# A change to a kernel

A Trainium2 kernel in raw Bass. Each change is traced through the code before it is run; then its result is given, and at the end why.

## The inputs

From the reference program:

~~~python
kernel_name = 'mk_adj_preln_d2_adj_r2_bd4ff5'
~~~

The reference program's inputs, by name, type and shape:

~~~text
x: float32 [16, 512, 128]
adj: float32 [512, 512]
L0_gnn_Wg0: float32 [128, 128]
L0_gnn_bg0: float32 [128]
L0_gnn_Wg1: float32 [128, 128]
L0_gnn_bg1: float32 [128]
L0_gnn_Wih: float32 [4, 512, 128]
L0_gnn_Whh: float32 [4, 512, 128]
L0_gnn_bih: float32 [4, 512]
L0_gnn_bhh: float32 [4, 512]
L1_gnn_W1: float32 [256, 128]
L1_gnn_b1: float32 [256]
L1_gnn_g1: float32 [256]
L1_gnn_be1: float32 [256]
L1_gnn_W2: float32 [128, 256]
L1_gnn_b2: float32 [128]
L1_gnn_g2: float32 [128]
L1_gnn_be2: float32 [128]
~~~

## The kernel

This version passes the check below. Parts that the changes do not touch are left out, as marked.

~~~python
import concourse.bass as bass
from concourse import mybir
from contextlib import ExitStack
F32 = mybir.dt.float32
F32R = mybir.dt.float32r
ALU = mybir.AluOpType
ACT = mybir.ActivationFunctionType
AX = mybir.AxisListType
EPS = 1e-5
P = 128
CHUNKS = 4
T = CHUNKS * P
BATCHES = 16
PER_ROUND = 4
ROUNDS = BATCHES // PER_ROUND
HALVES = 2
MAX_SKIP = 4
CHAINS = 2
SUBS = PER_ROUND // CHAINS
I_GATE, F_GATE, G_GATE, O_GATE = range(4)
STEPS = [(1, 0, 0, 1), (1, 0, 1, 1)] + [(p, s, 0, 2) for p in range(2, MAX_SKIP + 1) for s in range(p)]
ORDER = ([(chain, s) for chain in range(CHAINS) for s in range(SUBS)]
         + [(chain, s) for s in range(SUBS, len(STEPS)) for chain in range(CHAINS)])
N_SLOTS = ROUNDS * len(ORDER)
TURNS = [(r, chain, *STEPS[s]) for r in range(ROUNDS) for chain, s in ORDER]
N_TURNS = len(TURNS)
def tile_of(g):
    return g % CHAINS
def gates_of(step):
    return (I_GATE, G_GATE, O_GATE) if step == 0 else (F_GATE, I_GATE, G_GATE, O_GATE)
GATES_BEFORE, LATER_BEFORE, FIRST_BEFORE = [0], [0], [0]
# ... lines 32 to 35 left out
N_GATES = GATES_BEFORE[-1]
STEP_AT, CLASS_AT, LATER_CLASS_AT, PREV, LAST, EVEN_AT, STATES_AT = {}, {}, {}, {}, {}, {}, {}
# ... lines 38 to 51 left out
N_STEPS = len(STEP_AT)
N_CLASSES = len(CLASS_AT)
N_LATER_CLASSES = len(LATER_CLASS_AT)
N_FIRST = FIRST_BEFORE[-1]
GATE_BANKS = 6
LATE = BATCHES - PER_ROUND
SPILLED = BATCHES - 2 * PER_ROUND
END_ORDER = list(range(SPILLED, LATE)) + list(range(SPILLED)) + list(range(LATE, BATCHES))
DVE_HALVES = ((0, 0),)
ACT_HALVES = ((0, 1), (3, 1), (5, 1), (8, 1), (11, 1), (14, 1))
POOL_HALVES = tuple((k, half) for k in range(BATCHES) for half in range(HALVES)
                    if (k, half) not in DVE_HALVES + ACT_HALVES)
def halves_to(halves, k):
    return sum(j <= k for j, _ in halves)
AGG0, LIN0, LIN1, AGG1 = range(4)
EARLY = PER_ROUND
PRE_POS = {"stats": (-5, 4, 7, 13), "norm": (-2, 6, 10, 16),
           AGG0: (0, 8, 13, 18), LIN0: (1, 10, 14, 19), LIN1: (2, 11, 15, 20), AGG1: (4, 12, 17, 21)}
POST_POS = {"turn": (0, 1, 2, 3), "agg": (6, 9, 14, 19), "hid0": (7, 10, 16, 20), "hid1": (8, 11, 17, 21),
            "norm": (5, 7, 12, 17), "stats": (3, 5, 9, 15)}
IN_PROLOGUE = [(kind, EARLY + b) for kind, spots in PRE_POS.items() for b in range(PER_ROUND) if spots[b] < 0]
PRE_AFTER = [[(kind, n) for kind, spots in PRE_POS.items() for n in range(EARLY, BATCHES)
              if len(ORDER) * (n // PER_ROUND - 1) + spots[n % PER_ROUND] == slot] for slot in range(N_SLOTS)]
POST_AFTER = [[(kind, n) for kind, spots in POST_POS.items() for n in range(LATE)
               if len(ORDER) * (n // PER_ROUND + 1) + spots[n % PER_ROUND] == slot] for slot in range(N_SLOTS)]
DEG_SUM, DEG_TOKENS, DEG_POW, DINV_DIAG, DINV_ROWS = 3, 3, 4, 5, 7
HAT_CHUNK = (8, 11, 14, 17)
SPLITS = (AGG0, LIN0, LIN1, AGG1, "turn", "agg")
def batch_of(r, chain, sub):
    return PER_ROUND * r + SUBS * chain + sub
def class_count(r, chain, p):
    return CLASS_AT[(r, chain, 1, SUBS - 1) if p == 2 else (r, chain, p, 0)]
def build(nc, x, adj, Wg0, bg0, Wg1, bg1, Wih, Whh, bih, bhh, W1, b1, g1, be1, W2, b2, g2, be2, out):
    x_rows = x.rearrange("b (p c) d -> b p (c d)", c=CHUNKS)
    out_rows = out.rearrange("b (p c) d -> b p (c d)", c=CHUNKS)
    z_dram = nc.dram_tensor("z_spill", (SPILLED, P, HALVES * T), F32).ap()
    x1_dram = nc.dram_tensor("x1_spill", (LATE, P, T), F32).ap()
    whole = ExitStack()
    main = ExitStack()
    with whole:
        def sb(name, shape, dt=F32, ctx=whole):
            return ctx.enter_context(nc.sbuf_tensor(name, shape, dt))
        def pair(name, shape, ctx=whole):
            return [sb(f"{name}_{part}", shape, F32R, ctx) for part in ("hi", "lo")]
        def sem(name):
            return whole.enter_context(nc.semaphore(name))
# ... lines 98 to 100 left out
        minus_half, minus_one, eps = (sb(n, [P, CHUNKS]) for n in ("minus_half", "minus_one", "eps"))
        vec_rows = sb("vec_rows", [26, P])
        bhh_rows = sb("bhh_rows", [16, P])
        vec = sb("vec", [P, 26])
        gate_bias = sb("gate_bias", [P, 16])
        V_B1, V_G1, V_BE1, V_B2, V_G2, V_BE2 = 16, 18, 20, 22, 23, 24
        bias_rows = sb("bias_rows", [P, 2, P])
        wg0 = pair("wg0", [P, P])
        wg1 = pair("wg1", [P, P])
        bg0_row = sb("bg0_row", [P, P], F32R)
        rowsum_row = sb("rowsum_row", [P, T], F32R)
        bg1_row = sb("bg1_row", [P, T], F32R)
# ... lines 113 to 134 left out
        x_pre = sb("x_pre", [P, 2, T], F32, main)
# ... lines 136 to 156 left out
        wg_raw = h32_flat[:, 2 * T:2 * T + 2 * P].rearrange("p (a d) -> p a d", a=2)
        hat_t = z_ring[:, 0, 0:T]
        deg_fix = y_post[:, :].rearrange("p (c q) -> p c q", c=CHUNKS)
        gate_ps = [whole.enter_context(nc.psum_tensor(f"gate_ps{i}", [P, T], F32)) for i in range(GATE_BANKS)]
        pre_ps = whole.enter_context(nc.psum_tensor("pre_ps", [P, T], F32))
        post_ps = whole.enter_context(nc.psum_tensor("post_ps", [P, T], F32))
        def f32(ap):
            return ap.bitcast(F32)
        consts_ready = sem("consts_ready")
        adj_in, small_in, wlin_in = sem("adj_in"), sem("small_in"), sem("wlin_in")
        wih_in = [sem(f"wih_in{p}") for p in range(MAX_SKIP)]
        whh_in = [sem(f"whh_in{p}") for p in range(MAX_SKIP - 1)]
        setup_mm, setup_hi, setup_lo = sem("setup_mm"), sem("setup_hi"), sem("setup_lo")
        vec_ready, rows_hi, rows_ready = sem("vec_ready"), sem("rows_hi"), sem("rows_ready")
        wg_hi, wg_ready = sem("wg_hi"), sem("wg_ready")
        fix_part, fix_ready, deg_mm, deg_part, deg_ready = (
            sem("fix_part"), sem("fix_ready"), sem("deg_mm"), sem("deg_part"), sem("deg_ready"))
# ... lines 174 to 180 left out
        xpre_in = [sem(f"xpre_in{i}") for i in range(2)]
        pre_stats, pre_y, pre_nhi, pre_nlo = (sem(f"pre_{n}") for n in ("stats", "y", "nhi", "nlo"))
        pre_mm, pre_hi, pre_lo = sem("pre_mm"), sem("pre_hi"), sem("pre_lo")
# ... lines 184 to 187 left out
        post_stats, post_y, post_nhi, post_nlo = (sem(f"post_{n}") for n in ("stats", "y", "nhi", "nlo"))
# ... lines 189 to 200 left out
        BANKS = ([("adj", c) for c in range(CHUNKS)] + [("rowsum", 0), ("vec", 0)]
                 + [("wih", p) for p in range(MAX_SKIP)] + [("whh", p) for p in range(MAX_SKIP - 1)] + [("wlin", 0)])
        BANK_AT = {kind_i: k for k, kind_i in enumerate(BANKS)}
        PROLOGUE = ([("bank", k) for k in range(CHUNKS)] + [("stats", 0), ("stats", 1), ("bank", CHUNKS), ("rows", 0),
                                                            ("bank", CHUNKS + 1), ("norm", 0), ("norm", 1)])
        for _pair in range(2):
            for _k in range(4):
                PROLOGUE += [(_k, 2 * _pair), (_k, 2 * _pair + 1)]
                if _k in (AGG0, LIN1) and _pair == 0:
                    PROLOGUE += [("stats" if _k == AGG0 else "norm", n) for n in (2, 3)]
                if _k in (AGG0, LIN1) and _pair == 1:
                    PROLOGUE += [(kind, n) for kind, n in IN_PROLOGUE if kind == ("stats" if _k == AGG0 else "norm")]
                if 6 + 4 * _pair + _k < len(BANKS):
                    PROLOGUE.append(("bank", 6 + 4 * _pair + _k))
        def pre_number(n, k):
            return 8 * (n // 2) + 2 * k + n % 2 if n < EARLY else 4 * n + k
        def z_new(n):
            return z_ring[:, n % PER_ROUND, :] if n < LATE else z_back[:, n - PER_ROUND, :]
        def z_end(n):
            return z_back[:, n, :] if n < SPILLED else z_new(n)
        def x1_end(n):
            return x1_back[:, n, :] if n < LATE else x1[:, n % PER_ROUND, :]
        def class_of(chain, q, c):
            count = T // q
            return h32[:, chain, c:count * q:q, :], [part[:, chain, c * SUBS * count:(c + 1) * SUBS * count]
                                                     .rearrange("h (w b) -> h w b", b=SUBS) for part in by_class]
        def pre_parts(k, b, ps, i):
            if k == AGG0:
                return [part[:, :] for part in agg[i]], ps[:, :], ACT.Copy
            if k == LIN0:
                return [part[:, :, :] for part in h1[i]], ps[:, :].rearrange("h (p c) -> h c p", c=CHUNKS), ACT.Relu
            if k == LIN1:
                return [part[:, :, :].rearrange("p c h -> p (c h)") for part in u1[i]], ps[:, :], ACT.Copy
            return ([part[:, b % PER_ROUND, :].rearrange("h (s w) -> h s w", s=2) for part in lstm_in],
                    ps[:, :].rearrange("h (w s) -> h s w", s=2), ACT.Relu)
        block = whole.enter_context(nc.Block())
        @block.gpsimd
        def _(pool):
            nc.gpsimd.memset(ident[:, :], 0.0).then_inc(consts_ready, 1)
            pool.wait_ge(consts_ready, 1)
            nc.gpsimd.affine_select(out=ident[:, :], in_=ident[:, :], compare_op=ALU.not_equal, fill=1.0,
                                    base=0, pattern=[[-1, P]], channel_multiplier=1).then_inc(consts_ready, 1)
            nc.gpsimd.memset(f32(ones_r[:, :]), 1.0)
            for tile, value in ((minus_half, -0.5), (minus_one, -1.0), (eps, EPS)):
                nc.gpsimd.memset(tile[:, :], value)
            nc.gpsimd.memset(f32(bg0_row[:, :]), 0.0)
            nc.gpsimd.memset(f32(bg1_row[:, :]), 0.0)
            nc.gpsimd.memset(f32(rowsum_row[:, :]), 0.0)
            nc.gpsimd.memset(ones_f[:, :], 1.0).then_inc(consts_ready, 1)
            def layer_norm(n, y, src, mv, ln, stats, ready):
                pool.wait_ge(stats, n + 1)
                nc.gpsimd.tensor_tensor(ln[:, 0, :], mv[:, :, 1], eps[:, :], ALU.add)
                nc.gpsimd.tensor_tensor(ln[:, 2, :], mv[:, :, 0], minus_one[:, :], ALU.mult)
                nc.gpsimd.drain()
                nc.gpsimd.tensor_tensor(ln[:, 1, :], ln[:, 0, :], minus_half[:, :], ALU.pow)
                nc.gpsimd.drain()
                for c in range(CHUNKS):
                    last = nc.gpsimd.tensor_scalar(y[:, c * P:(c + 1) * P], src[:, c * P:(c + 1) * P],
                                                   ln[:, 2, c:c + 1], ln[:, 1, c:c + 1], ALU.add, ALU.mult)
                last.then_inc(ready, 1)
            def norm_pre(n):
                layer_norm(n, x_pre[:, n % 2, :], x_pre[:, n % 2, :], mv_pre[n % 2], ln_pre[n % 2], pre_stats, pre_y)
            def norm_post(n, y):
                layer_norm(n, y, x1[:, n % PER_ROUND, :], mv_post[n % 2], ln_post[n % 2], post_stats, post_y)
            for kind, n in PROLOGUE:
                if kind == "stats":
                    norm_pre(n)
            def later_class(r, chain, q, c):
                pool.wait_ge(later_hi, LATER_CLASS_AT[r, chain, q, c])
                states, (hi, lo) = class_of(chain, q, c)
                nc.gpsimd.tensor_tensor(lo, states, f32(hi), ALU.subtract).then_inc(later_lo, 1)
            for slot in range(N_SLOTS):
                r, chain, p, step, sub, nb = TURNS[slot]
# ... lines 274 to 286 left out
            def batch_norm(bn, var, rstd):
                nc.gpsimd.tensor_tensor(bn[:, 3, :], bn[:, 2, :], minus_half[:, 0:bn.shape[2]], ALU.pow)\
                    .then_inc(rstd, 1)
# ... lines 290 to 301 left out
            batch_norm(bn2, bn2_var, bn2_rstd)
            pool.wait_ge(bn2_ready, 1)
            for k, b in enumerate(END_ORDER):
                if k % 3 == 2:
                    zz = z_end(b)
                    nc.gpsimd.tensor_scalar(zz[:, T:2 * T], zz[:, 0:T], bn2[:, 4, 0:1], bn2[:, 5, 0:1],
                                            ALU.mult, ALU.add).then_inc(y_pool, 1)
        @block.sync
        def _(sp):
            sp.dma_start(adj_raw[:, :, :], adj.rearrange("(c p) s -> p c s", p=P)).then_inc(adj_in, 16)
            sp.dma_start(x_pre[:, 0, :], x_rows[0]).then_inc(xpre_in[0], 16)
            sp.dma_start(x_pre[:, 1, :], x_rows[1]).then_inc(xpre_in[1], 16)
            sp.dma_start(vec_rows[0:16, :], bih.rearrange("p (g h) -> (p g) h", g=4)).then_inc(small_in, 16)
            sp.dma_start(bhh_rows[:, :], bhh.rearrange("p (g h) -> (p g) h", g=4)).then_inc(small_in, 16)
            for row, v in ((V_B1, b1), (V_G1, g1), (V_BE1, be1)):
                sp.dma_start(vec_rows[row:row + 2, :], v.rearrange("(a h) -> a h", a=HALVES)).then_inc(small_in, 16)
            for row, v in ((V_B2, b2), (V_G2, g2), (V_BE2, be2), (V_BE2 + 1, be2)):
                sp.dma_start(vec_rows[row:row + 1, :], v.rearrange("(a h) -> a h", a=1)).then_inc(small_in, 16)
            for i, v in enumerate((bg0, bg1)):
                sp.dma_start(bias_rows[:, i, :], v.partition_broadcast(P)).then_inc(small_in, 16)
            for p in range(MAX_SKIP):
                sp.dma_start(wih_raw[:, 4 * p:4 * p + 4, :], Wih[p].rearrange("(g h) d -> h g d", g=4))\
                    .then_inc(wih_in[p], 16)
            for p in range(1, MAX_SKIP):
                sp.dma_start(whh_raw[:, 4 * p:4 * p + 4, :], Whh[p].rearrange("(g h) d -> h g d", g=4))\
                    .then_inc(whh_in[p - 1], 16)
            def load_x_pre(n):
                sp.wait_ge(pre_nlo, n - 1)
                sp.dma_start(x_pre[:, n % 2, :], x_rows[n]).then_inc(xpre_in[n % 2], 16)
            def load_x1(n):
                if n >= PER_ROUND:
                    sp.wait_ge(x1_out[n % PER_ROUND], 16 * (n // PER_ROUND))
                    sp.wait_ge(post_y, n - PER_ROUND + 1)
                sp.dma_start(x1[:, n % PER_ROUND, :], x_rows[n]).then_inc(x1_in[n % PER_ROUND], 16)
            def store_x1(n):
                sp.wait_ge(x1_ready, n + 1)
                sp.dma_start(x1_dram[n], x1[:, n % PER_ROUND, :]).then_inc(x1_out[n % PER_ROUND], 16)
            def spill_z(n):
                sp.wait_ge(z_ready, 2 * n + 2)
                sp.dma_start(z_dram[n], z_new(n)).then_inc(z_out[n % PER_ROUND], 16)
            load_x_pre(2)
            load_x_pre(3)
            for r in range(ROUNDS):
                m, n = PER_ROUND * (r + 1), PER_ROUND * (r - 1)
                if r == 0:
# ... lines 347 to 393 left out
            sp.wait_ge(stored, 16 * BATCHES)
        @block.scalar
        def _(act):
            act.dma_start(wg_raw[:, 0, :], Wg0).then_inc(wlin_in, 16)
            act.dma_start(wg_raw[:, 1, :], Wg1).then_inc(wlin_in, 16)
            act.dma_start(w1_raw, W1.rearrange("(a h) d -> h a d", a=HALVES)).then_inc(wlin_in, 16)
            act.dma_start(w2_raw, W2.rearrange("o (a h) -> o a h", a=HALVES)).then_inc(wlin_in, 16)
            def rows_hi_parts():
                act.wait_ge(wlin_in, 64)
                nc.scalar.activation(wg0[0][:, :], wg_raw[:, 0, :], ACT.Copy)
                nc.scalar.activation(wg1[0][:, :], wg_raw[:, 1, :], ACT.Copy).then_inc(wg_hi, 1)
                act.wait_ge(small_in, 11 * 16)
                act.wait_ge(consts_ready, 3)
                for row in (0, 32, 64):
                    nc.scalar.activation(bg0_row[row:row + 1, :], bias_rows[row:row + 1, 0, :], ACT.Copy)
                for row in (0, 32):
                    for c in range(CHUNKS):
                        last = nc.scalar.activation(bg1_row[row:row + 1, c * P:(c + 1) * P],
                                                    bias_rows[row:row + 1, 1, :], ACT.Copy)
                last.then_inc(rows_hi, 1)
            def bank_hi(k):
                kind, i = BANKS[k]
                act.wait_ge(setup_mm, k + 1)
                ps = gate_ps[k % GATE_BANKS]
                if kind == "adj":
                    last = nc.scalar.activation(adj_t[0][:, i, :], ps[:, :], ACT.Copy)
                elif kind == "vec":
                    last = nc.scalar.activation(vec[:, 0:25], ps[:, 0:25], ACT.Copy)
                elif kind == "rowsum":
                    for row in (0, 32, 64):
                        last = nc.scalar.activation(rowsum_row[row:row + 1, :], ps[row:row + 1, :], ACT.Copy)
                elif kind == "wih":
                    g0 = 0 if i else 1
                    src = ps[:, g0 * P:4 * P]
                    if i:
                        last = nc.scalar.activation(wih[0][:, i, :, :].rearrange("p g h -> p (g h)"), src, ACT.Copy)
                    else:
                        nc.scalar.activation(wih[0][:, 0, I_GATE, :], ps[:, 0:P], ACT.Copy)
                        last = nc.scalar.activation(wih[0][:, 0, G_GATE:, :].rearrange("p g h -> p (g h)"),
                                                    ps[:, G_GATE * P:4 * P], ACT.Copy)
                elif kind == "whh":
                    last = nc.scalar.activation(whh[0][:, i, :, :].rearrange("p g h -> p (g h)"), ps[:, :], ACT.Copy)
                else:
                    nc.scalar.activation(w1[0][:, :, :].rearrange("p a h -> p (a h)"), ps[:, 0:2 * P], ACT.Copy)
                    last = nc.scalar.activation(w2[0][:, :, :].rearrange("p a h -> p (a h)"), ps[:, 2 * P:], ACT.Copy)
                last.then_inc(setup_hi, 1)
            def normed(n, y, dst, ready, done):
                act.wait_ge(ready, n + 1)
                nc.scalar.activation(dst[0][:, :, :].rearrange("p c d -> p (c d)"), y, ACT.Relu).then_inc(done, 1)
            def pre_unit(k, q, b, ps, i):
                act.wait_ge(pre_mm, q + 1)
                dst, src, func = pre_parts(k, b, ps, i)
                nc.scalar.activation(dst[0], src, func).then_inc(pre_hi, 1)
            for kind, i in PROLOGUE:
                if kind == "bank":
                    bank_hi(i)
                elif kind == "rows":
                    rows_hi_parts()
                elif kind == "norm":
                    normed(i, x_pre[:, i % 2, :], nrm[i % 2], pre_y, pre_nhi)
                elif kind != "stats":
                    pre_unit(kind, pre_number(i, kind), i, (pre_ps, post_ps)[i % 2], i % 2)
            def hid_out(n, half, ps):
                act.wait_ge(hid_mm, 2 * n + half + 1)
                if half == 0 and PER_ROUND <= n < LATE:
                    act.wait_ge(z_out[n % PER_ROUND], 16 * (n // PER_ROUND))
                nc.scalar.activation(z_new(n)[:, half * T:(half + 1) * T], ps[:, :], ACT.Identity,
                                     bias=vec[:, V_B1 + half:V_B1 + half + 1]).then_inc(z_ready, 1)
            def agg_out(n, ps, i):
                act.wait_ge(agg_mm, n + 1)
                nc.scalar.activation(agg[i][0][:, :], ps[:, :], ACT.Copy).then_inc(agg_hi, 1)
# ... lines 465 to 491 left out
            def even_tokens(g):
                r, chain, p, step, sub, nb = TURNS[g]
                act.wait_ge(h_done, g + 1)
                if r > 0:
                    act.wait_ge(turn_mm, batch_of(r - 1, chain, sub) + 1)
                nc.scalar.activation(h32[:, chain, 0::2, sub], cell[:, tile_of(g), 0:T // 2], ACT.Copy)\
                    .then_inc(even_done, 1)
# ... lines 499 to 527 left out
            def z2_out(k):
                act.wait_ge(out_mm, k + 1)
                nc.scalar.activation(z_end(END_ORDER[k])[:, 0:T], gate_ps[k % GATE_BANKS][:, :], ACT.Identity,
                                     bias=vec[:, V_B2:V_B2 + 1]).then_inc(z2_ready, 1)
            def hid_t(k, half):
                b = END_ORDER[k]
                if b < SPILLED:
                    act.wait_ge(z_in[b], 16)
                zz = z_end(b)[:, half * T:(half + 1) * T]
                nc.scalar.activation(zz, zz, ACT.Identity, bias=bn1[:, 5, half:half + 1],
                                     scale=bn1[:, 4, half:half + 1]).then_inc(t_act, 1)
# ... lines 539 to 562 left out
        def _(dve):
            def low(dst, src, hi, relu=False):
                if relu:
                    return nc.vector.scalar_tensor_tensor(out=dst, in0=src, scalar=0.0, in1=f32(hi),
                                                          op0=ALU.max, op1=ALU.subtract)
                return nc.vector.tensor_tensor(dst, src, f32(hi), ALU.subtract)
            def rows_lo_parts():
                dve.wait_ge(wg_hi, 1)
                low(wg0[1][:, :], wg_raw[:, 0, :], wg0[0][:, :])
                low(wg1[1][:, :], wg_raw[:, 1, :], wg1[0][:, :]).then_inc(wg_ready, 1)
                dve.wait_ge(rows_hi, 1)
                low(bg0_row[64:65, :], bias_rows[64:65, 0, :], bg0_row[64:65, :])
                for c in range(CHUNKS):
                    part = bg1_row[32:33, c * P:(c + 1) * P]
                    last = low(part, bias_rows[32:33, 1, :], part)
                last.then_inc(rows_ready, 1)
            def bank_lo(k):
                kind, i = BANKS[k]
                dve.wait_ge(setup_hi, k + 1)
                ps = gate_ps[k % GATE_BANKS]
                if kind == "adj":
                    last = low(adj_t[1][:, i, :], ps[:, :], adj_t[0][:, i, :])
                elif kind == "vec":
                    last = nc.vector.tensor_tensor(gate_bias[:, :], ps[:, 32:48], vec[:, 0:16], ALU.add)
                elif kind == "rowsum":
                    last = low(rowsum_row[32:33, :], ps[32:33, :], rowsum_row[32:33, :])
                elif kind == "wih" and i == 0:
                    low(wih[1][:, 0, I_GATE, :], ps[:, 0:P], wih[0][:, 0, I_GATE, :])
                    last = low(wih[1][:, 0, G_GATE:, :].rearrange("p g h -> p (g h)"), ps[:, G_GATE * P:4 * P],
                               wih[0][:, 0, G_GATE:, :].rearrange("p g h -> p (g h)"))
                elif kind in ("wih", "whh"):
                    w = wih if kind == "wih" else whh
                    hi, lo = (part[:, i, :, :].rearrange("p g h -> p (g h)") for part in w)
                    last = low(lo, ps[:, :], hi)
                else:
                    for n, w in enumerate((w1, w2)):
                        hi, lo = (part[:, :, :].rearrange("p a h -> p (a h)") for part in w)
                        last = low(lo, ps[:, 2 * n * P:2 * (n + 1) * P], hi)
                last.then_inc(setup_lo, 1)
            def stats(src, bn, mv, ready):
                for c in range(CHUNKS):
                    nc.vector.bn_stats(bn[:, c, :], src[:, c * P:(c + 1) * P])
                nc.vector.drain()
                for c in range(CHUNKS):
                    last = nc.vector.bn_aggr(mv[:, c, :], bn[:, c, :])
                last.then_inc(ready, 1)
            def stats_pre(n):
                dve.wait_ge(xpre_in[n % 2], 16 * (n // 2 + 1))
                stats(x_pre[:, n % 2, :], bn_pre[n % 2], mv_pre[n % 2], pre_stats)
            def stats_post(n):
                dve.wait_ge(x1_ready, n + 1)
                stats(x1[:, n % PER_ROUND, :], bn_post[n % 2], mv_post[n % 2], post_stats)
            def normed(n, y, dst, hi_done, done):
                dve.wait_ge(hi_done, n + 1)
                hi, lo = (part[:, :, :].rearrange("p c d -> p (c d)") for part in dst)
                low(lo, y, hi, relu=True).then_inc(done, 1)
            def pre_unit(k, q, b, ps, i):
                dve.wait_ge(pre_hi, q + 1)
                dst, src, func = pre_parts(k, b, ps, i)
                low(dst[1], src, dst[0], relu=func == ACT.Relu).then_inc(pre_lo, 1)
            for kind, i in PROLOGUE:
                if kind == "bank":
                    bank_lo(i)
                    if i == CHUNKS + 2:
                        dve.wait_ge(adj_in, 16)
                        dve.wait_ge(consts_ready, 3)
                        for c in range(CHUNKS):
                            last = nc.vector.tensor_tensor(deg_fix[:, c, :], adj_raw[:, c, c * P:(c + 1) * P],
# ... lines 631 to 635 left out
                                                           ALU.subtract)
                        last.then_inc(fix_ready, 1)
                elif kind == "rows":
                    rows_lo_parts()
                elif kind == "stats":
                    stats_pre(i)
                elif kind == "norm":
                    normed(i, x_pre[:, i % 2, :], nrm[i % 2], pre_nhi, pre_nlo)
                else:
                    pre_unit(kind, pre_number(i, kind), i, (pre_ps, post_ps)[i % 2], i % 2)
            def turned(n, ps):
                dve.wait_ge(turn_mm, n + 1)
                dve.wait_ge(x1_in[n % PER_ROUND], 16 * (n // PER_ROUND + 1))
                mine = x1[:, n % PER_ROUND, :]
                nc.vector.tensor_tensor(mine, ps[:, :], mine, ALU.add).then_inc(x1_ready, 1)
            def agg_out(n, ps, i):
                dve.wait_ge(agg_hi, n + 1)
                low(agg[i][1][:, :], ps[:, :], agg[i][0][:, :]).then_inc(agg_lo, 1)
            def hid_stats(n, half):
                dve.wait_ge(z_ready, 2 * n + half + 1)
                nc.vector.bn_stats(stats1[:, half, n, :], z_new(n)[:, half * T:(half + 1) * T]).then_inc(z_stats, 1)
# ... lines 657 to 698 left out
                def first_class(q):
                    dve.wait_ge(h_done, g + 1)
                    if q == 3:
                        dve.wait_ge(even_done, EVEN_AT[r, chain])
                    src, (hi, lo) = class_of(chain, q, 0)
                    nc.vector.tensor_copy(hi, src).then_inc(class_hi, 1)
                    dve.wait_ge(class_hi, CLASS_AT[r, chain, q, 0])
                    low(lo, src, hi).then_inc(class_lo, 1)
# ... lines 707 to 782 left out
            def batch_norm(groups, bn, gamma, beta, mv, var, rstd, scale, part, ready):
                for a, group in enumerate(groups):
                    last = nc.vector.bn_aggr(bn[:, 0:2, a], group)
                last.then_inc(mv, 1)
                dve.wait_ge(mv, 1)
                nc.vector.tensor_scalar(bn[:, 2, :], bn[:, 1, :], EPS, None, ALU.add).then_inc(var, 1)
                dve.wait_ge(rstd, 1)
                nc.vector.tensor_tensor(bn[:, 4, :], bn[:, 3, :], gamma, ALU.mult).then_inc(scale, 1)
                dve.wait_ge(scale, 1)
                nc.vector.tensor_tensor(bn[:, 5, :], bn[:, 0, :], bn[:, 4, :], ALU.mult).then_inc(part, 1)
                dve.wait_ge(part, 1)
                nc.vector.tensor_tensor(bn[:, 5, :], beta, bn[:, 5, :], ALU.subtract).then_inc(ready, 1)
# ... lines 795 to 799 left out
            def hid_t(k, half):
                b = END_ORDER[k]
                if b < SPILLED:
                    dve.wait_ge(z_in[b], 16)
                zz = z_end(b)[:, half * T:(half + 1) * T]
                nc.vector.tensor_scalar(zz, zz, bn1[:, 4, half:half + 1], bn1[:, 5, half:half + 1], ALU.mult, ALU.add)\
                    .then_inc(t_dve, 1)
            def z2_stat(k):
                dve.wait_ge(z2_ready, k + 1)
                nc.vector.bn_stats(stats2[:, k, :], z_end(END_ORDER[k])[:, 0:T]).then_inc(z2_stats, 1)
# ... lines 810 to 829 left out
        def _(pe):
            def product(ps, w, m, start, stop):
                nc.tensor.matmul(ps, w[0], m[0], start=start, stop=False)
                nc.tensor.matmul(ps, w[1], m[0], start=False, stop=False)
                return nc.tensor.matmul(ps, w[0], m[1], start=False, stop=stop)
            def bank(k):
                kind, i = BANKS[k]
                if k >= GATE_BANKS:
                    pe.wait_ge(setup_lo, k - GATE_BANKS + 1)
                ps = gate_ps[k % GATE_BANKS]
                if kind == "adj":
                    if i == 0:
                        pe.wait_ge(adj_in, 16)
                        pe.wait_ge(consts_ready, 3)
                    for c in range(CHUNKS):
                        last = nc.tensor.transpose(ps[:, c * P:(c + 1) * P], adj_raw[:, c, i::CHUNKS], ident[:, :])
                elif kind == "vec":
                    pe.wait_ge(small_in, 11 * 16)
                    nc.tensor.transpose(ps[:, 0:26], vec_rows[:, :], ident[0:26, 0:26])
                    last = nc.tensor.transpose(ps[:, 32:48], bhh_rows[:, :], ident[0:16, 0:16])
                elif kind == "rowsum":
                    pe.wait_ge(setup_lo, CHUNKS)
                    for c in range(CHUNKS):
                        nc.tensor.matmul(ps[:, :], ones_r[:, :], adj_t[0][:, c, :], start=c == 0, stop=False)
                        last = nc.tensor.matmul(ps[:, :], ones_r[:, :], adj_t[1][:, c, :], start=False,
                                                stop=c == CHUNKS - 1)
                elif kind in ("wih", "whh"):
                    pe.wait_ge((wih_in if kind == "wih" else whh_in)[i], 16)
                    for g in range(4):
                        if kind == "wih" and i == 0 and g == F_GATE:
                            continue
                        raw = wih_raw[:, 4 * i + g, :] if kind == "wih" else whh_raw[:, 4 * (i + 1) + g, :]
                        last = nc.tensor.transpose(ps[:, g * P:(g + 1) * P], raw, ident[:, :])
                else:
                    for a in range(HALVES):
                        nc.tensor.transpose(ps[:, a * P:(a + 1) * P], w1_raw[:, a, :], ident[:, :])
                        last = nc.tensor.transpose(ps[:, (2 + a) * P:(3 + a) * P], w2_raw[:, a, :], ident[:, :])
                last.then_inc(setup_mm, 1)
            def pre_unit(k, n, ps, i):
                done = pre_number(n, k) - (n < EARLY)
                if done > 0:
                    pe.wait_ge(pre_lo, done)
                if k == AGG0:
                    pe.wait_ge(pre_nlo, n + 1)
                    for c in range(CHUNKS):
                        last = product(ps[:, :], [part[:, c, :] for part in nrm[i]],
                                       [part[:, c, :] for part in adj_t], c == 0, c == CHUNKS - 1)
                elif k == LIN0:
                    nc.tensor.matmul(ps[:, :], bg0_row[:, :], rowsum_row[:, :], start=True, stop=False)
                    last = product(ps[:, :], [part[:, :] for part in wg0], [part[:, :] for part in agg[i]], False, True)
                elif k == LIN1:
                    nc.tensor.matmul(ps[:, :], ones_r[:, :], bg1_row[:, :], start=True, stop=False)
                    for c in range(CHUNKS):
                        last = product(ps[:, c * P:(c + 1) * P], [part[:, c, :] for part in h1[i]],
                                       [part[:, :] for part in wg1], False, c == CHUNKS - 1)
                else:
                    for c in range(CHUNKS):
                        last = product(ps[:, :], [part[:, c, :] for part in u1[i]],
                                       [part[:, c, :] for part in adj_t], c == 0, c == CHUNKS - 1)
                last.then_inc(pre_mm, 1)
            for kind, i in PROLOGUE:
                if kind == "bank":
                    bank(i)
                elif kind not in ("stats", "norm", "rows"):
                    if kind == LIN0 and i == 0:
                        pe.wait_ge(setup_lo, CHUNKS + 1)
                        pe.wait_ge(wg_ready, 1)
                        pe.wait_ge(rows_ready, 1)
                    pre_unit(kind, i, (pre_ps, post_ps)[i % 2], i % 2)
            pe.wait_ge(setup_lo, len(BANKS))
            def turn(n, ps):
                pe.wait_ge(h_done, LAST[n // PER_ROUND, n % PER_ROUND // SUBS] + 1)
                for c in range(CHUNKS):
                    last = nc.tensor.transpose(ps[:, c * P:(c + 1) * P],
                                               h32[:, n % PER_ROUND // SUBS, c::CHUNKS, n % SUBS], ident[:, :])
                last.then_inc(turn_mm, 1)
            def agg_mms(n, ps, i):
                pe.wait_ge(post_nlo, n + 1)
                for c in range(CHUNKS):
                    last = product(ps[:, :], [part[:, c, :] for part in nrm[i]], [part[:, c, :] for part in hat],
                                   c == 0, c == CHUNKS - 1)
                last.then_inc(agg_mm, 1)
            def hid_mms(half, ps, i):
                product(ps[:, :], [part[:, half, :] for part in w1], [part[:, :] for part in agg[i]], True, True)\
                    .then_inc(hid_mm, 1)
# ... lines 915 to 932 left out
            def lstm_turn(g):
# ... lines 934 to 946 left out
                        pe.wait_ge(step_lo, STEP_AT[PREV[g]])
                for j, gt in enumerate(gates_of(step)):
                    k = GATES_BEFORE[g] + j
                    if k >= GATE_BANKS:
                        pe.wait_ge(gates_act, k - GATE_BANKS + 1)
                    ps = gate_ps[k % GATE_BANKS][:, 0:size]
                    last = product(ps, [part[:, p - 1, gt, :] for part in wih], inputs, True, step == 0)
# ... lines 954 to 1025 left out
_INS = ['x', 'adj'] + ['L0_gnn_' + n for n in ('Wg0', 'bg0', 'Wg1', 'bg1', 'Wih', 'Whh', 'bih', 'bhh')] \
    + ['L1_gnn_' + n for n in ('W1', 'b1', 'g1', 'be1', 'W2', 'b2', 'g2', 'be2')]
def kernel(**inputs):
# ... lines 1029 to 1033 left out
    for name in _INS:
        a = np.ascontiguousarray(inputs[name])
        arrays[f"in_{name}"] = a
        args.append(nc.dram_tensor(f"in_{name}", a.shape, mybir.dt.from_np(a.dtype), kind="ExternalInput").ap())
    out = nc.dram_tensor("out", inputs["x"].shape, F32, kind="ExternalOutput").ap()
# ... lines 1039 to 1042 left out
~~~

## The check

Each version is built for the chip and then run in the instruction-level simulator with its race detector on. The run must end, and the outputs must be finite and agree with the reference within bounds. A version can fail by a data race, a semaphore race, a deadlock, NaN or inf, wrong values, a read of memory that it has not written, or a refusal by the build. The simulator fills memory that was never written with NaN and refuses most reads of bytes that still belong to an earlier tile.

## Change 1, to the kernel above

~~~diff
--- before.py
+++ after.py
@@ -54,6 +54,7 @@
 N_LATER_CLASSES = len(LATER_CLASS_AT)
 N_FIRST = FIRST_BEFORE[-1]
 GATE_BANKS = 6
+SETUP_BANKS = 4
 LATE = BATCHES - PER_ROUND
 SPILLED = BATCHES - 2 * PER_ROUND
 END_ORDER = list(range(SPILLED, LATE)) + list(range(SPILLED)) + list(range(LATE, BATCHES))
@@ -163,11 +164,12 @@
         def f32(ap):
             return ap.bitcast(F32)
         consts_ready = sem("consts_ready")
-        adj_in, small_in, wlin_in = sem("adj_in"), sem("small_in"), sem("wlin_in")
+        adj_in, small_in, wlin_in, wg_in, bias_in = (
+            sem(n) for n in ("adj_in", "small_in", "wlin_in", "wg_in", "bias_in"))
         wih_in = [sem(f"wih_in{p}") for p in range(MAX_SKIP)]
         whh_in = [sem(f"whh_in{p}") for p in range(MAX_SKIP - 1)]
         setup_mm, setup_hi, setup_lo = sem("setup_mm"), sem("setup_hi"), sem("setup_lo")
-        vec_ready, rows_hi, rows_ready = sem("vec_ready"), sem("rows_hi"), sem("rows_ready")
+        rows_hi, rows_ready = sem("rows_hi"), sem("rows_ready")
         wg_hi, wg_ready = sem("wg_hi"), sem("wg_ready")
         fix_part, fix_ready, deg_mm, deg_part, deg_ready = (
             sem("fix_part"), sem("fix_ready"), sem("deg_mm"), sem("deg_part"), sem("deg_ready"))
@@ -201,19 +203,21 @@
         BANKS = ([("adj", c) for c in range(CHUNKS)] + [("rowsum", 0), ("vec", 0)]
                  + [("wih", p) for p in range(MAX_SKIP)] + [("whh", p) for p in range(MAX_SKIP - 1)] + [("wlin", 0)])
         BANK_AT = {kind_i: k for k, kind_i in enumerate(BANKS)}
-        PROLOGUE = ([("bank", k) for k in range(CHUNKS)] + [("stats", 0), ("stats", 1), ("bank", CHUNKS), ("rows", 0),
-                                                            ("bank", CHUNKS + 1), ("norm", 0), ("norm", 1)])
-        for _pair in range(2):
-            for _k in range(4):
-                PROLOGUE += [(_k, 2 * _pair), (_k, 2 * _pair + 1)]
-                if _k in (AGG0, LIN1) and _pair == 0:
-                    PROLOGUE += [("stats" if _k == AGG0 else "norm", n) for n in (2, 3)]
-                if _k in (AGG0, LIN1) and _pair == 1:
-                    PROLOGUE += [(kind, n) for kind, n in IN_PROLOGUE if kind == ("stats" if _k == AGG0 else "norm")]
-                if 6 + 4 * _pair + _k < len(BANKS):
-                    PROLOGUE.append(("bank", 6 + 4 * _pair + _k))
+        PROLOGUE = ([("stats", 0), ("stats", 1), ("bank", 0), ("norm", 0), ("bank", 1), ("bank", 2), ("bank", 3),
+                     ("norm", 1), ("stats", 2), (AGG0, 0), ("rows", 0), ("bank", 4), ("rows", 1), (AGG0, 1), (LIN0, 0),
+                     ("bank", 5), ("norm", 2), ("stats", 3), ("bank", 6), (LIN0, 1), (AGG0, 2), ("norm", 3),
+                     ("bank", 7), (LIN1, 0), (LIN1, 1), (LIN0, 2), ("bank", 8), (AGG0, 3), (AGG1, 0), ("bank", 9),
+                     (LIN0, 3), (LIN1, 2), (AGG1, 1), ("bank", 10)]
+                    + [(kind, n) for kind, n in IN_PROLOGUE if kind == "stats"]
+                    + [(LIN1, 3), ("bank", 11), (AGG1, 2), ("bank", 12)]
+                    + [(kind, n) for kind, n in IN_PROLOGUE if kind == "norm"]
+                    + [(AGG1, 3), ("bank", 13)])
+        assert sorted(i for kind, i in PROLOGUE if kind == "bank") == list(range(len(BANKS)))
+        UNITS = [(n, kind) for kind, n in PROLOGUE if kind in (AGG0, LIN0, LIN1, AGG1)]
         def pre_number(n, k):
-            return 8 * (n // 2) + 2 * k + n % 2 if n < EARLY else 4 * n + k
+            return UNITS.index((n, k)) if n < EARLY else 4 * n + k
+        def prologue_ps(n):
+            return (pre_ps, post_ps, gate_ps[SETUP_BANKS], gate_ps[SETUP_BANKS + 1])[n]
         def z_new(n):
             return z_ring[:, n % PER_ROUND, :] if n < LATE else z_back[:, n - PER_ROUND, :]
         def z_end(n):
@@ -245,7 +249,6 @@
                 nc.gpsimd.memset(tile[:, :], value)
             nc.gpsimd.memset(f32(bg0_row[:, :]), 0.0)
             nc.gpsimd.memset(f32(bg1_row[:, :]), 0.0)
-            nc.gpsimd.memset(f32(rowsum_row[:, :]), 0.0)
             nc.gpsimd.memset(ones_f[:, :], 1.0).then_inc(consts_ready, 1)
             def layer_norm(n, y, src, mv, ln, stats, ready):
                 pool.wait_ge(stats, n + 1)
@@ -308,8 +311,8 @@
                                             ALU.mult, ALU.add).then_inc(y_pool, 1)
         @block.sync
         def _(sp):
+            sp.dma_start(x_pre[:, 0, :], x_rows[0]).then_inc(xpre_in[0], 16)
             sp.dma_start(adj_raw[:, :, :], adj.rearrange("(c p) s -> p c s", p=P)).then_inc(adj_in, 16)
-            sp.dma_start(x_pre[:, 0, :], x_rows[0]).then_inc(xpre_in[0], 16)
             sp.dma_start(x_pre[:, 1, :], x_rows[1]).then_inc(xpre_in[1], 16)
             sp.dma_start(vec_rows[0:16, :], bih.rearrange("p (g h) -> (p g) h", g=4)).then_inc(small_in, 16)
             sp.dma_start(bhh_rows[:, :], bhh.rearrange("p (g h) -> (p g) h", g=4)).then_inc(small_in, 16)
@@ -317,17 +320,17 @@
                 sp.dma_start(vec_rows[row:row + 2, :], v.rearrange("(a h) -> a h", a=HALVES)).then_inc(small_in, 16)
             for row, v in ((V_B2, b2), (V_G2, g2), (V_BE2, be2), (V_BE2 + 1, be2)):
                 sp.dma_start(vec_rows[row:row + 1, :], v.rearrange("(a h) -> a h", a=1)).then_inc(small_in, 16)
-            for i, v in enumerate((bg0, bg1)):
-                sp.dma_start(bias_rows[:, i, :], v.partition_broadcast(P)).then_inc(small_in, 16)
             for p in range(MAX_SKIP):
                 sp.dma_start(wih_raw[:, 4 * p:4 * p + 4, :], Wih[p].rearrange("(g h) d -> h g d", g=4))\
                     .then_inc(wih_in[p], 16)
+            def load_x_pre(n):
+                sp.wait_ge(pre_nlo, n - 1)
+                sp.dma_start(x_pre[:, n % 2, :], x_rows[n]).then_inc(xpre_in[n % 2], 16)
+            load_x_pre(2)
+            load_x_pre(3)
             for p in range(1, MAX_SKIP):
                 sp.dma_start(whh_raw[:, 4 * p:4 * p + 4, :], Whh[p].rearrange("(g h) d -> h g d", g=4))\
                     .then_inc(whh_in[p - 1], 16)
-            def load_x_pre(n):
-                sp.wait_ge(pre_nlo, n - 1)
-                sp.dma_start(x_pre[:, n % 2, :], x_rows[n]).then_inc(xpre_in[n % 2], 16)
             def load_x1(n):
                 if n >= PER_ROUND:
                     sp.wait_ge(x1_out[n % PER_ROUND], 16 * (n // PER_ROUND))
@@ -339,8 +342,6 @@
             def spill_z(n):
                 sp.wait_ge(z_ready, 2 * n + 2)
                 sp.dma_start(z_dram[n], z_new(n)).then_inc(z_out[n % PER_ROUND], 16)
-            load_x_pre(2)
-            load_x_pre(3)
             for r in range(ROUNDS):
                 m, n = PER_ROUND * (r + 1), PER_ROUND * (r - 1)
                 if r == 0:
@@ -394,34 +395,38 @@
             sp.wait_ge(stored, 16 * BATCHES)
         @block.scalar
         def _(act):
-            act.dma_start(wg_raw[:, 0, :], Wg0).then_inc(wlin_in, 16)
-            act.dma_start(wg_raw[:, 1, :], Wg1).then_inc(wlin_in, 16)
+            act.dma_start(wg_raw[:, 0, :], Wg0).then_inc(wg_in, 16)
+            act.dma_start(wg_raw[:, 1, :], Wg1).then_inc(wg_in, 16)
+            for i, v in enumerate((bg0, bg1)):
+                act.dma_start(bias_rows[:, i, :], v.partition_broadcast(P)).then_inc(bias_in, 16)
             act.dma_start(w1_raw, W1.rearrange("(a h) d -> h a d", a=HALVES)).then_inc(wlin_in, 16)
             act.dma_start(w2_raw, W2.rearrange("o (a h) -> o a h", a=HALVES)).then_inc(wlin_in, 16)
-            def rows_hi_parts():
-                act.wait_ge(wlin_in, 64)
-                nc.scalar.activation(wg0[0][:, :], wg_raw[:, 0, :], ACT.Copy)
-                nc.scalar.activation(wg1[0][:, :], wg_raw[:, 1, :], ACT.Copy).then_inc(wg_hi, 1)
-                act.wait_ge(small_in, 11 * 16)
-                act.wait_ge(consts_ready, 3)
-                for row in (0, 32, 64):
-                    nc.scalar.activation(bg0_row[row:row + 1, :], bias_rows[row:row + 1, 0, :], ACT.Copy)
-                for row in (0, 32):
-                    for c in range(CHUNKS):
-                        last = nc.scalar.activation(bg1_row[row:row + 1, c * P:(c + 1) * P],
-                                                    bias_rows[row:row + 1, 1, :], ACT.Copy)
+            act.wait_ge(consts_ready, 3)
+            nc.scalar.activation(vec[:, 25:26], minus_half[:, 0:1], ACT.Sigmoid)
+            def rows_hi_parts(i):
+                if i == 0:
+                    act.wait_ge(wg_in, 32)
+                    nc.scalar.activation(wg0[0][:, :], wg_raw[:, 0, :], ACT.Copy)
+                    nc.scalar.activation(wg1[0][:, :], wg_raw[:, 1, :], ACT.Copy).then_inc(wg_hi, 1)
+                    act.wait_ge(bias_in, 32)
+                    for row in (0, 32, 64):
+                        last = nc.scalar.activation(bg0_row[row:row + 1, :], bias_rows[row:row + 1, 0, :], ACT.Copy)
+                else:
+                    for row in (0, 32):
+                        for c in range(CHUNKS):
+                            last = nc.scalar.activation(bg1_row[row:row + 1, c * P:(c + 1) * P],
+                                                        bias_rows[row:row + 1, 1, :], ACT.Copy)
                 last.then_inc(rows_hi, 1)
             def bank_hi(k):
                 kind, i = BANKS[k]
                 act.wait_ge(setup_mm, k + 1)
-                ps = gate_ps[k % GATE_BANKS]
+                ps = gate_ps[k % SETUP_BANKS]
                 if kind == "adj":
                     last = nc.scalar.activation(adj_t[0][:, i, :], ps[:, :], ACT.Copy)
                 elif kind == "vec":
                     last = nc.scalar.activation(vec[:, 0:25], ps[:, 0:25], ACT.Copy)
                 elif kind == "rowsum":
-                    for row in (0, 32, 64):
-                        last = nc.scalar.activation(rowsum_row[row:row + 1, :], ps[row:row + 1, :], ACT.Copy)
+                    last = nc.scalar.activation(rowsum_row[:, :], ps[:, :], ACT.Copy)
                 elif kind == "wih":
                     g0 = 0 if i else 1
                     src = ps[:, g0 * P:4 * P]
@@ -448,11 +453,11 @@
                 if kind == "bank":
                     bank_hi(i)
                 elif kind == "rows":
-                    rows_hi_parts()
+                    rows_hi_parts(i)
                 elif kind == "norm":
                     normed(i, x_pre[:, i % 2, :], nrm[i % 2], pre_y, pre_nhi)
                 elif kind != "stats":
-                    pre_unit(kind, pre_number(i, kind), i, (pre_ps, post_ps)[i % 2], i % 2)
+                    pre_unit(kind, pre_number(i, kind), i, prologue_ps(i), i % 2)
             def hid_out(n, half, ps):
                 act.wait_ge(hid_mm, 2 * n + half + 1)
                 if half == 0 and PER_ROUND <= n < LATE:
@@ -566,20 +571,23 @@
                     return nc.vector.scalar_tensor_tensor(out=dst, in0=src, scalar=0.0, in1=f32(hi),
                                                           op0=ALU.max, op1=ALU.subtract)
                 return nc.vector.tensor_tensor(dst, src, f32(hi), ALU.subtract)
-            def rows_lo_parts():
-                dve.wait_ge(wg_hi, 1)
-                low(wg0[1][:, :], wg_raw[:, 0, :], wg0[0][:, :])
-                low(wg1[1][:, :], wg_raw[:, 1, :], wg1[0][:, :]).then_inc(wg_ready, 1)
-                dve.wait_ge(rows_hi, 1)
-                low(bg0_row[64:65, :], bias_rows[64:65, 0, :], bg0_row[64:65, :])
-                for c in range(CHUNKS):
-                    part = bg1_row[32:33, c * P:(c + 1) * P]
-                    last = low(part, bias_rows[32:33, 1, :], part)
+            def rows_lo_parts(i):
+                if i == 0:
+                    dve.wait_ge(wg_hi, 1)
+                    low(wg0[1][:, :], wg_raw[:, 0, :], wg0[0][:, :])
+                    low(wg1[1][:, :], wg_raw[:, 1, :], wg1[0][:, :]).then_inc(wg_ready, 1)
+                    dve.wait_ge(rows_hi, 1)
+                    last = low(bg0_row[64:65, :], bias_rows[64:65, 0, :], bg0_row[64:65, :])
+                else:
+                    dve.wait_ge(rows_hi, 2)
+                    for c in range(CHUNKS):
+                        part = bg1_row[32:33, c * P:(c + 1) * P]
+                        last = low(part, bias_rows[32:33, 1, :], part)
                 last.then_inc(rows_ready, 1)
             def bank_lo(k):
                 kind, i = BANKS[k]
                 dve.wait_ge(setup_hi, k + 1)
-                ps = gate_ps[k % GATE_BANKS]
+                ps = gate_ps[k % SETUP_BANKS]
                 if kind == "adj":
                     last = low(adj_t[1][:, i, :], ps[:, :], adj_t[0][:, i, :])
                 elif kind == "vec":
@@ -623,7 +631,7 @@
             for kind, i in PROLOGUE:
                 if kind == "bank":
                     bank_lo(i)
-                    if i == CHUNKS + 2:
+                    if i == len(BANKS) - 1:
                         dve.wait_ge(adj_in, 16)
                         dve.wait_ge(consts_ready, 3)
                         for c in range(CHUNKS):
@@ -636,13 +644,13 @@
                                                            ALU.subtract)
                         last.then_inc(fix_ready, 1)
                 elif kind == "rows":
-                    rows_lo_parts()
+                    rows_lo_parts(i)
                 elif kind == "stats":
                     stats_pre(i)
                 elif kind == "norm":
                     normed(i, x_pre[:, i % 2, :], nrm[i % 2], pre_nhi, pre_nlo)
                 else:
-                    pre_unit(kind, pre_number(i, kind), i, (pre_ps, post_ps)[i % 2], i % 2)
+                    pre_unit(kind, pre_number(i, kind), i, prologue_ps(i), i % 2)
             def turned(n, ps):
                 dve.wait_ge(turn_mm, n + 1)
                 dve.wait_ge(x1_in[n % PER_ROUND], 16 * (n // PER_ROUND + 1))
@@ -834,9 +842,9 @@
                 return nc.tensor.matmul(ps, w[0], m[1], start=False, stop=stop)
             def bank(k):
                 kind, i = BANKS[k]
-                if k >= GATE_BANKS:
-                    pe.wait_ge(setup_lo, k - GATE_BANKS + 1)
-                ps = gate_ps[k % GATE_BANKS]
+                if k >= SETUP_BANKS:
+                    pe.wait_ge(setup_lo, k - SETUP_BANKS + 1)
+                ps = gate_ps[k % SETUP_BANKS]
                 if kind == "adj":
                     if i == 0:
                         pe.wait_ge(adj_in, 16)
@@ -844,7 +852,7 @@
                     for c in range(CHUNKS):
                         last = nc.tensor.transpose(ps[:, c * P:(c + 1) * P], adj_raw[:, c, i::CHUNKS], ident[:, :])
                 elif kind == "vec":
-                    pe.wait_ge(small_in, 11 * 16)
+                    pe.wait_ge(small_in, 9 * 16)
                     nc.tensor.transpose(ps[:, 0:26], vec_rows[:, :], ident[0:26, 0:26])
                     last = nc.tensor.transpose(ps[:, 32:48], bhh_rows[:, :], ident[0:16, 0:16])
                 elif kind == "rowsum":
@@ -861,17 +869,21 @@
                         raw = wih_raw[:, 4 * i + g, :] if kind == "wih" else whh_raw[:, 4 * (i + 1) + g, :]
                         last = nc.tensor.transpose(ps[:, g * P:(g + 1) * P], raw, ident[:, :])
                 else:
+                    pe.wait_ge(wlin_in, 32)
                     for a in range(HALVES):
                         nc.tensor.transpose(ps[:, a * P:(a + 1) * P], w1_raw[:, a, :], ident[:, :])
                         last = nc.tensor.transpose(ps[:, (2 + a) * P:(3 + a) * P], w2_raw[:, a, :], ident[:, :])
                 last.then_inc(setup_mm, 1)
             def pre_unit(k, n, ps, i):
-                done = pre_number(n, k) - (n < EARLY)
-                if done > 0:
-                    pe.wait_ge(pre_lo, done)
+                if n >= EARLY:
+                    pe.wait_ge(pre_lo, pre_number(n, k))
+                elif k != AGG0:
+                    pe.wait_ge(pre_lo, pre_number(n, k - 1) + 1)
                 if k == AGG0:
                     pe.wait_ge(pre_nlo, n + 1)
                     for c in range(CHUNKS):
+                        if n == 0:
+                            pe.wait_ge(setup_lo, c + 1)
                         last = product(ps[:, :], [part[:, c, :] for part in nrm[i]],
                                        [part[:, c, :] for part in adj_t], c == 0, c == CHUNKS - 1)
                 elif k == LIN0:
@@ -895,7 +907,9 @@
                         pe.wait_ge(setup_lo, CHUNKS + 1)
                         pe.wait_ge(wg_ready, 1)
                         pe.wait_ge(rows_ready, 1)
-                    pre_unit(kind, i, (pre_ps, post_ps)[i % 2], i % 2)
+                    if kind == LIN1 and i == 0:
+                        pe.wait_ge(rows_ready, 2)
+                    pre_unit(kind, i, prologue_ps(i), i % 2)
             pe.wait_ge(setup_lo, len(BANKS))
             def turn(n, ps):
                 pe.wait_ge(h_done, LAST[n // PER_ROUND, n % PER_ROUND // SUBS] + 1)
@@ -947,6 +961,8 @@
                         pe.wait_ge(step_lo, STEP_AT[PREV[g]])
                 for j, gt in enumerate(gates_of(step)):
                     k = GATES_BEFORE[g] + j
+                    if k == SETUP_BANKS:
+                        pe.wait_ge(pre_lo, 4 * EARLY)
                     if k >= GATE_BANKS:
                         pe.wait_ge(gates_act, k - GATE_BANKS + 1)
                     ps = gate_ps[k % GATE_BANKS][:, 0:size]
~~~

### Trace

1. The diff, in order.
   - `SETUP_BANKS = 4` is added.
   - Semaphores `wg_in` and `bias_in` are added; `vec_ready` is dropped.
   - `PROLOGUE` is rewritten, with `UNITS`, a new `pre_number` and `prologue_ps` (units of n = 2, 3 go to `gate_ps[4]`, `gate_ps[5]`).
   - Pool: the memset of `rowsum_row` goes.
   - SP: `x_pre` goes before adj, the bias loads leave, and `load_x_pre(2)`, `load_x_pre(3)` precede the Whh loads.
   - ACT: bias loads, a Sigmoid into `vec[:, 25:26]`, `rows_hi_parts` in two parts, a whole-tile `rowsum_row` copy.
   - DVE: `rows_lo_parts` in two parts; the `deg_fix` block moves behind bank 13.
   - PE: bank reuse by 4, `small_in` 9*16, `wlin_in` 32, new `pre_lo` waits, `setup_lo` c+1, `rows_ready` 2, and `pre_lo` 16 at gate 4.

2. Semaphore totals. `small_in` now gets bih, bhh, three pairs and four single rows: 2 + 3 + 4 = 9, and PE waits 9*16. `wg_in`, `bias_in` and `wlin_in` each get two DMAs and every wait is 32, the full total. The Trainium skill's DMA page says only the full count means all data landed, and each wait is full.

3. Does a moved read lose its guard? ACT's old `wlin_in` 64 also covered PE's `w1_raw`; PE now has `pe.wait_ge(wlin_in, 32)`. `consts_ready` 3 is now waited on by ACT before any activation, so the zeroing of `bg0_row` and `bg1_row` precedes rows 0, 32, 64. DVE's reads of `bias_rows` and `wg_raw` follow `rows_hi` and `wg_hi` from ACT, which has waited for the DMAs. Guarded.

4. `rowsum_row` without the memset. Bank 4 multiplies `ones_r` (128 columns, since LIN1 uses it to fill 128 output partitions) by `adj_t`, so all 128 rows of the bank are written, and `activation(rowsum_row[:, :], ps[:, :])` fills all rows. Row 32 then becomes lo. In LIN0 the stationary `bg0_row` is zero outside rows 0, 32, 64, so the other rows add 0 times a finite sum. Values unchanged: hi·hi, hi·lo, lo·hi.

5. The Sigmoid. It reads `minus_half[:, 0:1]`, set before the third `consts_ready` increment, and writes column 25 of the 26-column `vec`. Bank "vec" writes 0:25 only, as before, so no reader had data in column 25. Operands are legal SBUF for ACT.

6. Numbering. `UNITS` order (kind,n): AGG0 0, AGG0 1, LIN0 0, LIN0 1, AGG0 2, LIN1 0, LIN1 1, LIN0 2, AGG0 3, AGG1 0, LIN0 3, LIN1 2, AGG1 1, LIN1 3, AGG1 2, AGG1 3, indices 0 to 15. PE, ACT and DVE walk the same list, so `pre_mm`, `pre_hi`, `pre_lo` rise in that order. LIN0 0 waits `pre_lo` 1, LIN1 2 waits index 7 + 1 = 8, AGG1 3 waits 13 + 1 = 14. Unit 4 waits 16, all of them. Banks appear in order 0 to 13, so `setup_*` counts also agree.

7. Are shared two-slot buffers overwritten early?
   - `agg[0]`: AGG0 2 comes after LIN0 0 in the list; ACT, on reaching AGG0 2, has already waited for LIN0 0's `pre_mm`, so PE's read is over. `agg[1]`: LIN0 1 precedes AGG0 3.
   - `h1`: LIN1 0 and LIN1 1 precede LIN0 2 and LIN0 3.
   - `u1`: AGG1 0 precedes LIN1 2; AGG1 1 precedes LIN1 3.
   - `nrm`: AGG0 0 precedes norm 2, AGG0 1 precedes norm 3, AGG0 2 precedes norm 4.
   - DVE's lo write follows ACT's hi in each case. All hold.

8. PSUM. Bank k uses `gate_ps[k % 4]` and waits `setup_lo` k-3: bank 4 waits 1, bank 9 waits 6, bank 13 waits 10. The four units' banks (pre, post, 4, 5) are disjoint from 0..3, and within one n the wait on unit k-1's `pre_lo` frees the bank. LSTM gates 0..3 follow `setup_lo` 14; gates 4 and 5 (turn 1) follow `pre_lo` 16 by the new wait; later gates wait for `gates_act`. Engines therefore never meet in a bank.

9. Could the earlier `load_x_pre` stall SP? `load_x_pre(2)` waits `pre_nlo` 1, from norm 0, which needs stats 0, Pool and ACT only. `load_x_pre(3)` waits 2, from norm 1 after bank 3. Neither needs Whh, whose first use is bank 10. On DVE, stats 2 stands after norm 1 and needs only `pre_nlo` 1; stats 3 stands after norm 2. Slot 0 is reloaded after both readers of norm 0. No cycle there.

10. rows. LIN0 0 waits `rows_ready` 1 after ("rows", 0); LIN1 0 waits 2 after ("rows", 1). `rows_hi` gets one increment per part, and DVE waits 1 then 2. AGG0 0 waits `setup_lo` 1..4 chunk by chunk, and units 1..3 come later on PE.

11. `IN_PROLOGUE` is stats 4 and norm 4. Stats 4 needs SP's `load_x_pre(4)`, with `pre_nlo` 3 from norm 2, listed earlier. The lines of SP's `r == 0` branch are left out. If they waited on `fix_ready` ahead of that load there would be a cycle, as `fix_ready` now comes after stats 4 on DVE; no printed line says so.

12. The moved `deg_fix`. It reads `adj_raw` and writes `y_post` after bank 13's `setup_lo`. PE can start turn 0 meanwhile. Where `adj_raw` lies is not printed, so whether another tile shares its bytes cannot be settled. The consumer, the degree step at slot 3, is left out (deg_steps); `fix_ready` is the semaphore provided for it. `y_post` is written by the post norms only from the next round on.

13. A left-out `lstm_turn` wait on `pre_lo` might hold an old number. PE passes `pe.wait_ge(setup_lo, len(BANKS))` first, and DVE's bank 13 stands after AGG1 3 in the list, so all 16 lows have been done before turn 0. This closes it whatever the number.

14. Weighing. Every printed wait on a step of the common list was matched by an earlier item, and the two-slot buffers hold. The riskiest new access is PE's use of `gate_ps[4]` and `gate_ps[5]` by prologue units, closed by `pe.wait_ge(pre_lo, 4 * EARLY)`. What remains is the late `deg_fix` against unseen lines: a race over `adj_raw`, or a deadlock at `load_x_pre(4)`. The forecast is a pass.

Verdict before the run: it passes the check (chance of passing: 77 in 100).

### Result

The version failed with a data race.

~~~text
RaceCondition: Single-core race (core 0)
READ(eps) without proper synchronization with prior op WRITE(eps) which is Pool instruction #11, but this READ is only synchronized with Pool instructions through #5.
Prior Instruction I-60 :  PL Memset out=[dt.float32@eps_set:[[4, 128], [1, 4]]] mode=Const constant=925353388 
Current Instruction I-65 :  PL TensorTensor wait:S[pre_stats]>=1 out=[dt.float32@ln_pre0_set:[[12, 128], [1, 4]]] in=[dt.float32@mv_pre0_set+1:[[8, 128], [2, 4]], dt.float32@eps_set:[[4, 128], [1, 4]]] op=AluOpType.add 
~~~

## Trying a fix

Current instruction I-65 is the first `ALU.add` in `layer_norm`: behind `pre_stats` >= 1 it reads `eps`, which Pool instruction #11, memset I-60, wrote. Its ordering reaches Pool only through #5. Pool program order does not supply completion. Before the change, DVE took banks 0 to 3 before stats 0, so `pre_stats` 1 carried a chain `setup_hi`, `setup_mm`, PE's `consts_ready` 3 back to the memsets. The new `PROLOGUE` starts with `("stats", 0), ("stats", 1)`, and DVE then waits only for `xpre_in`. `minus_one` loses the same cover. Pool needs its own wait for the third `consts_ready`, raised by the last memset. One wait before all norms covers the three constants and keeps the early stats; moving stats behind bank 0 would undo them.

~~~diff
--- before.py
+++ after.py
@@ -251,4 +251,5 @@
             nc.gpsimd.memset(f32(bg1_row[:, :]), 0.0)
             nc.gpsimd.memset(ones_f[:, :], 1.0).then_inc(consts_ready, 1)
+            pool.wait_ge(consts_ready, 3)
             def layer_norm(n, y, src, mv, ln, stats, ready):
                 pool.wait_ge(stats, n + 1)
~~~

Pool raises `consts_ready` exactly three times before the new wait, so 3 is reached without another engine and no cycle arises. The last memset follows those of `eps`, `minus_one` and `minus_half`, so every later Pool read of them is ordered. No space or count changes. ACT and PE already wait for 3 themselves. What remains is a fault hidden so far, chiefly the late `deg_fix` against left-out users of `adj_raw` or `y_post`; a pass is more likely. Chance of passing: 77 in 100.

The patched version passed the check.

The run confirms that Pool's missing order after its own memsets was the fault: with the one wait added the check passes (the patched version was not run on a chip). The patch cures the fault and covers all three constants. It gives up only that Pool's first norm could begin before the `ones_f` memset had completed; the early stats and the new list stay. The pass also shows that the late `deg_fix` hid no second fault for this check. This check asks for no further mending.

## Why change 1 failed

The rule that decides the case: a semaphore orders a read only after the work that its increments follow, and Pool's program order does not by itself prove that its earlier write has completed. The `eps` memset carries no increment of its own; the next one is on the `ones_f` memset. Before the change PE's wait for that increment protected the read, through the banks that DVE took ahead of its first stats.

On a chip the harm is doubtful (not run). The Trainium skill's GPSIMD page names stale reads of partitions that a different core wrote. Both operands start at partition 0, so the same core writes and reads each partition, and it starts an instruction only after finishing its share of the one before. Likely only the checker objects, though the page does not say that a finished share has landed in SBUF.

The trace in hindsight. No step asked what Pool's `layer_norm` reads. Step 9 came nearest: it noted that norm 0 "needs stats 0, Pool and ACT only" and used this to rule out a stall, without asking what stats 0 no longer waits for. Its "only" was also too strong: in the new list `("bank", 0)` stands ahead of `("norm", 0)`, so ACT and DVE wait on PE and the adj load first; SP issues that load earlier, so the step's conclusion of no stall holds. Step 3 checked the guards of moved reads for ACT, PE and DVE, not for Pool, and credited the new ACT wait on `consts_ready`, which Pool's first reads of `eps` do not pass through. Step 14 then said that every printed wait was matched, which does not show that every read has a wait. Its "What remains is the late `deg_fix`" was false: the unordered reads of Pool's constants, all in printed lines, remained too.

The printed code held the answer: `layer_norm` waits only for `stats` before it reads `eps[:, :]` and `minus_one[:, :]`, and Pool's only own wait before that was `pool.wait_ge(consts_ready, 1)`.

The worries of steps 11 and 12, a cycle at `load_x_pre(4)` and the late `deg_fix`, did not occur in the patched version, which differs from the failing one only by the one wait.

To carry over. When a reordering moves a producer ahead of work that held a wait, list every consumer that relied on that wait through the producer's semaphore, including reads by the same Pool queue of constants that it set without an increment.
